# A change to a kernel

A Trainium2 kernel in raw Bass. Each change is traced through the code before it is run; then its result is given, and at the end why.

## The inputs

From the reference program:

~~~python
kernel_name = 'mk_adj_resnorm_d4_adj_r2_c87d3d'
~~~

The reference program's inputs, by name, type and shape:

~~~text
x: float32 [128, 64, 384]
adj: float32 [128, 64, 64]
L0_gnn_Wq: float32 [384, 384]
L0_gnn_Wk: float32 [384, 384]
L0_gnn_Wv: float32 [384, 384]
L0_gnn_bv: float32 [384]
L0_gnn_Wo: float32 [384, 384]
L0_gnn_bo: float32 [384]
L1_gnn_Wq: float32 [384, 384]
L1_gnn_bq: float32 [384]
L1_gnn_Wk: float32 [384, 384]
L1_gnn_bk: float32 [384]
L1_gnn_Wv: float32 [384, 384]
L1_gnn_bv: float32 [384]
L1_gnn_beta: float32 []
L2_gnn_Wl: float32 [2, 384, 384]
L2_gnn_bl: float32 [2, 384]
L2_gnn_Ws: float32 [2, 384, 384]
L2_gnn_bs: float32 [2, 384]
L2_gnn_Wr: float32 [2, 384, 384]
L2_gnn_br: float32 [2, 384]
L2_gnn_ln_w: float32 [2, 384]
L2_gnn_ln_b: float32 [2, 384]
L3_gnn_Wq: float32 [384, 384]
L3_gnn_Wk: float32 [384, 384]
L3_gnn_Wv: float32 [384, 384]
L3_gnn_bv: float32 [384]
L3_gnn_Wo: float32 [384, 384]
L3_gnn_bo: float32 [384]
~~~

## The kernel

This version passes the check below. Parts that the changes do not touch are left out, as marked.

~~~python
from contextlib import ExitStack
import concourse.bass as bass
from concourse import mybir
F32 = mybir.dt.float32
F32R = mybir.dt.float32r
ALU = mybir.AluOpType
ACT = mybir.ActivationFunctionType
AX = mybir.AxisListType
P = 128
NODES = 64
D = 384
KT = D // P
# ... lines 13 to 15 left out
UNITS = 4
# ... lines 17 to 22 left out
def counted(value):
    return not isinstance(value, int) or value > 0
def inside(index, count):
    return not isinstance(index, int) or 0 <= index < count
def over_groups(eng, groups, group, peeled=1):
    pairs = groups // 2
    for par in range(2):
        group(par, 0, par)
    with eng.Fori(1, pairs - peeled) as pair:
        for par in range(2):
            group(pair * 2 + par, pair, par)
    for pair in range(pairs - peeled, pairs):
        for par in range(2):
# ... lines 36 to 40 left out
class Shared:
    def __init__(self, nc, ctx, first_mat, first_rows):
        def sb(name, shape, dt=F32):
# ... lines 44 to 50 stand in the diff
        self.epsi = sb("epsi", [P, 1])
        self.v2 = [sb(f"v2{b}", [P, UNITS * GPU, PAIRS, 64]) for b in range(2)]
        self.even_odd = sb("even_odd", [P, 2])
        self.raw = [sb(f"raw{m}", [P, KT, D]) for m in range(4)]
# ... lines 55 to 60 stand in the diff
            nc.alloc_semaphore(x) for x in ("dve_turn", "act_x", "low_x", "dve_wt", "act_w", "dve_w"))
        self.s_raw = [nc.alloc_semaphore(f"s_raw{m}") for m in range(4)]
# ... lines 63 to 69 stand in the diff
                for j in parts:
# ... lines 71 to 73 left out
            def _(sp):
                first(sp, (0, 1))
            @block.scalar
            def _(act):
                first(act, (2, 3))
            @block.gpsimd
            def _(pool):
# ... lines 81 to 86 left out
                nc.gpsimd.affine_select(out=self.ident[:, :], in_=self.ones[:, :], compare_op=ALU.is_equal, fill=0.0,
                                        base=0, pattern=[[-1, P]], channel_multiplier=1).then_inc(c_const, 1)
                nc.gpsimd.memset(self.even_odd[:, :], 0.0).then_inc(c_heads, 1)
# ... lines 90 to 102 stand in the diff
            self.loads[m] += 16
# ... lines 104 to 113 left out
    def load(self, sp, mats, turned, free=None):
# ... lines 115 to 120 left out
        self.k, self.src_x, self.mats, self.turned, self.W = k, spread(src), mats, turned, W
        self.rows_base, self.w_base, self.wt_base = KT * 16 * k, 3 * KT * k, 3 * KT * turned_before
        self.tiles_turned, self.tiles_split = tiles_turned, tiles_split
class Pass:
    def __init__(self, nc, ctx, tag):
        self.nc, self.ctx, self.tag, self.sems = nc, ctx, tag, []
    def sb(self, name, shape, dt=F32):
        return self.ctx.enter_context(self.nc.sbuf_tensor(f"{self.tag}_{name}", shape, dt))
    def ps(self, name, shape):
        return self.ctx.enter_context(self.nc.psum_tensor(f"{self.tag}_{name}", shape, F32))
    def sem(self, name):
        self.sems.append(self.nc.alloc_semaphore(f"{self.tag}_{name}"))
        return self.sems[-1]
def attention_pass(nc, tag, src, dst, adj, me, row_bias_cols, scale, wo, bv, bo, beta, edge_factor, groups,
                   shared, nxt):
    units = groups * UNITS
# ... lines 137 to 139 left out
    with ExitStack() as ctx:
        a = Pass(nc, ctx, tag)
        W = me.W
        rb, wb = me.rows_base, me.w_base
# ... lines 144 to 148 left out
        betas = a.sb("betas", [P, 1])
# ... lines 150 to 155 stand in the diff
        qT = [a.sb(f"qT{b}", [P, KT, ROWS]) for b in range(2)]
        k2 = [a.sb(f"k2{b}", [P, KT, 2, ROWS]) for b in range(2)]
        v2, even_odd = shared.v2, shared.even_odd
# ... lines 159 to 164 left out
        oT = [a.sb(f"oT{b}", [P, 2, KT, P], F32R) for b in range(2)] if wo else None
        scaled = None if wo else [a.sb(f"scaled{b}", [P, D]) for b in range(2)]
# ... lines 167 to 173 stand in the diff
        ps_o = a.ps("ps_o", [P, 512])
        ps_y = a.ps("ps_y", [P, 512])
        ps_p = [a.ps(f"ps_p{b}", [P, 512]) for b in range(2)]
        s_small = a.sem("s_small")
        c_zero = a.sem("c_zero")
# ... lines 179 to 188 stand in the diff
        dve_m0, dve_rinv, dve_res, dve_bn, dve_mv, act_nm, ready_y = (
            a.sem(x) for x in ("dve_m0", "dve_rinv", "dve_res", "dve_bn", "dve_mv", "act_nm", "act_y" if wo else "dve_y"))
        pool_sub, pool_p, pool_ve, pool_rs, pool_v, pool_xr, pool_res = (
# ... lines 192 to 202 stand in the diff
            bank = BANKS[pos]
            while True:
                pos -= 1
                if pos < 0:
                    i, pos = i - 1, pos + len(AHEAD)
                if BANKS[pos] == bank:
# ... lines 209 to 216 stand in the diff
        @block.sync
        def _(sp):
            def rows_in(g, gpar):
                if not has_rows(g):
                    return
                if counted(rb + KT * (g - 1)):
                    sp.wait_ge(dve_turn, rb + KT * (g - 1))
# ... lines 224 to 229 stand in the diff
                shared.load_matrix(sp, 3, me.mats[3], False)
            sp.wait_ge(c_zero, 1)
# ... lines 232 to 268 left out
            rows(units - 1, groups - 1, 3)
# ... lines 270 to 277 stand in the diff
                if inside(n, units):
                    pool.wait_ge(dve_mv, n + 1)
                    nc.gpsimd.tensor_tensor(ln[b][:, 8:9], ln[b][:, 7:8], epst[:, :], ALU.add).then_inc(pool_ve, 1)
# ... lines 281 to 292 left out
            def add_rows(n, count, b):
                if not inside(n, units):
                    return
                pool.wait_ge(s_xr[b], 16 * (count + 1))
                pool.wait_ge(dve_o, n + 1)
                if counted(n - 1):
                    pool.wait_ge(ready_y, n - 1)
                nc.gpsimd.tensor_tensor(res[b][:, :], scaled[b][:, :], xr[b][:, :], ALU.add).then_inc(pool_res, 1)
            def rows_low(g, gpar, t):
                if not has_rows(g) or isinstance(g, int) and KT * g + t < me.tiles_split:
                    return
                pool.wait_ge(act_x, rb + KT * g + t + 1)
                nc.gpsimd.tensor_tensor(xT[gpar][:, 1, t, :], xF[gpar][:, t, :], xT[gpar][:, 0, t, :].bitcast(F32),
                                        ALU.subtract).then_inc(low_x, 1)
# ... lines 307 to 313 stand in the diff
            pool.wait_ge(s_small, 16 * n_small)
            def group(i, pair, par):
# ... lines 316 to 323 stand in the diff
                    nc.gpsimd.tensor_tensor(pr[b][:, :, :], sc[b][:, :, :],
                                            st[b][:, 0, :].unsqueeze(2).to_broadcast([P, HEADS, NODES]),
                                            ALU.subtract).then_inc(pool_sub, 1)
# ... lines 327 to 332 left out
                    nc.gpsimd.tensor_tensor(pr[b][:, :, :], pr[b][:, :, :],
# ... lines 334 to 339 stand in the diff
                else:
                    add_rows(n, n // 2, n % 2)
# ... lines 342 to 344 left out
        def _(pe):
            def output_weights():
                pe.wait_ge(s_raw[3], loaded[3])
                for t in range(KT):
                    if t == 2:
                        pe.wait_ge(dve_wo, 1)
                    for o in range(KT):
                        last = nc.tensor.transpose((ps_o, ps_y)[t % 2][:, o * P:(o + 1) * P],
# ... lines 353 to 372 stand in the diff
                            last = nc.tensor.matmul(bank[:, :D], rows[:, l, t, o * P:(o + 1) * P], W[2][:, r, t, :],
# ... lines 374 to 380 left out
                last.then_inc(pe_p, 1)
# ... lines 382 to 389 stand in the diff
                for t in range(KT):
# ... lines 391 to 435 left out
            def output(n, b):
                if not inside(n, units) or not wo:
                    return
                pe.wait_ge(act_o, n + 1)
                if counted(n):
                    pe.wait_ge(dve_res, n)
                pe.wait_ge(dve_o, n + 1)
                for c, (l, r) in enumerate(SPLIT):
                    for t in range(KT):
# ... lines 445 to 456 stand in the diff
                for pos in BETWEEN[s][c]:
                    ahead(i, par, pos)
            def group(i, pair, par):
# ... lines 460 to 465 stand in the diff
                    probs_T(n - 1, 1 - s % 2)
                    fill(i, par, s, 1)
                    if s < UNITS - 1:
                        scores_may(n + 1, i, s + 1)
                    else:
                        scores_may(n + 1, i + 1, 0)
                    output(n - 2, ps % 2)
                    fill(i, par, s, 2)
            scores_may(0, 0, 0)
            over_groups(pe, groups, group)
            values(units - 2, 1, UNITS - 2)
            probs_T(units - 1, 1)
            output(units - 2, 0)
# ... lines 479 to 481 left out
        def _(act):
            def weight_high(feed, step, bank):
                m, t = divmod(step, KT)
                if feed.turned:
                    act.wait_ge(dve_wt, feed.wt_base + step + 1)
                else:
                    act.wait_ge(s_raw[m], (loaded if feed is me else shared.loads)[m])
                got = bank[:, :D] if feed.turned else raw[m][:, t, :]
                nc.scalar.activation(feed.W[m][:, 0, t, :], got, ACT.Copy).then_inc(act_w, 1)
            def output_weight_high(t):
                act.wait_ge(pe_wo, t + 1)
                nc.scalar.activation(W[3][:, 0, t, :], (ps_o, ps_y)[t % 2][:, :D], ACT.Copy).then_inc(act_wo, 1)
            def rows_high(g, gpar, t):
                if not has_rows(g) or isinstance(g, int) and KT * g + t < me.tiles_split:
# ... lines 496 to 505 stand in the diff
                        if counted(UNITS * (g - 1)):
# ... lines 507 to 512 left out
                    else:
                        for j in range(2):
                            if row_bias_cols:
                                i = nc.scalar.activation(k2[gpar][:, o, j, :], bank[:, :], ACT.Identity,
                                                         bias=kbm[:, j, o:o + 1], scale=even_odd[:, j:j + 1])
# ... lines 518 to 524 stand in the diff
                        act.wait_ge(pe_o, UNITS * (g - 2) + u + 1)
                    for g2 in range(GPU):
                        for odd in range(2):
                            got = bank[g2 * NODES:(g2 + 1) * NODES, :D].rearrange("p (h o d) -> p h o d", o=2, d=32)
                            i = nc.scalar.activation(v2[gpar][64 * odd:64 * odd + 64, GPU * u + g2, :, 32 * odd:32 * odd + 32],
# ... lines 530 to 538 stand in the diff
            if me.k == 0:
                shared.load_matrix(act, 2, me.mats[2], True)
            for t in range(KT):
                rows_high(0, 0, t)
            if me.k == 0:
                for step in range(steps):
                    weight_high(me, step, w_bank(step))
# ... lines 546 to 557 stand in the diff
            def probs_T(n, b):
                if not inside(n, units):
# ... lines 560 to 579 left out
            def normed(n, count, b):
# ... lines 581 to 583 left out
                nc.scalar.activation(ln[b][:, 10:11], ln[b][:, 6:7], ACT.Copy, scale=-1.0).then_inc(act_nm, 1)
                act.wait_ge(pool_rs, n + 1)
# ... lines 586 to 593 stand in the diff
                for s in range(UNITS):
                    n = i * UNITS + s
# ... lines 596 to 614 stand in the diff
            probs_T(units - 1, 1)
# ... lines 616 to 620 left out
        def _(dve):
            nc.vector.memset(bvs[:, :, :], 0.0).then_inc(c_zero, 1)
            def weight_turned(feed, step, bank, banks):
                m, t = divmod(step, KT)
                if not feed.turned:
                    return
                dve.wait_ge(s_raw[m], (loaded if feed is me else shared.loads)[m])
                if step >= banks:
                    dve.wait_ge(dve_w, feed.w_base + step - banks + 1)
                nc.vector.transpose(bank[:, :D], blocks(raw[m])[:, :, 32 * t:32 * t + 32]).then_inc(dve_wt, 1)
            def weight_low(feed, step, bank):
                m, t = divmod(step, KT)
                dve.wait_ge(act_w, feed.w_base + step + 1)
                got = bank[:, :D] if feed.turned else raw[m][:, t, :]
                nc.vector.tensor_tensor(feed.W[m][:, 1, t, :], got, feed.W[m][:, 0, t, :].bitcast(F32),
                                        ALU.subtract).then_inc(dve_w, 1)
# ... lines 637 to 732 left out
            def normed(n, count, b):
                if not inside(n, units) or wo:
# ... lines 735 to 742 stand in the diff
                dve.wait_ge(s_small, 16 * n_small)
# ... lines 744 to 761 left out
            def group(i, pair, par):
                ni[0], pi[0] = i, pair
                for s in range(UNITS):
# ... lines 765 to 771 left out
                    if s == 2:
                        edges(i + 1, pair + (1 if par else 0), 1 - par)
# ... lines 774 to 788 stand in the diff
# ... lines 789 to 794 left out
def digcn_pass(nc, tag, dst, adj, me, row_biases, ln_scale, ln_shift, residual_src, groups, shared, nxt):
    units = groups * UNITS
    LEFT, RIGHT, SELF = range(3)
    adj_g = adj.rearrange("(i u p) k -> i p u k", u=UNITS, p=P)
    dst_n = dst.rearrange("(n p) d -> n p d", p=P)
    ends = residual_src is not None
    if ends:
        res_u = residual_src.rearrange("(i u p) d -> i u p d", u=UNITS, p=P)
    with ExitStack() as ctx:
        a = Pass(nc, ctx, tag)
        W = me.W
        rb, wb = me.rows_base, me.w_base
# ... lines 807 to 819 stand in the diff
        before = a.sb("before", [P, P])
# ... lines 821 to 823 left out
        dve_turn, act_x, pool_x = shared.dve_turn, shared.act_x, shared.low_x
        dve_wt, act_w, dve_w = shared.dve_wt, shared.act_w, shared.dve_w
# ... lines 826 to 831 left out
        diag = [a.sb(f"diag{b}", [P, UNITS]) for b in range(2)]
# ... lines 833 to 835 left out
        hs = [a.sb(f"hs{b}", [P, D]) for b in range(2)]
        c0 = [a.sb(f"c0{b}", [P, D]) for b in range(2)]
        c1 = [a.sb(f"c1{b}", [P, D]) for b in range(2)]
        c2 = [a.sb(f"c2{b}", [P, D]) for b in range(2)]
# ... lines 840 to 846 stand in the diff
        ps_a = a.ps("ps_a", [P, 512])
        products_all = ps_u[:, :UNITS * NODES].rearrange("p (u c) -> p u c", u=UNITS)
        ps_gain = a.ps("ps_gain", [P, 512])
        ps_shift = a.ps("ps_shift", [P, 512])
# ... lines 851 to 857 stand in the diff
            a.sem(x) for x in ("act_h", "act_e", "act_a", "act_z", "act_y"))
        dve_s, dve_u, dve_mx, dve_sum, dve_dsum, dve_deps, dve_rs, dve_wide, dve_pk, dve_dg = (
            a.sem(x) for x in ("dve_s", "dve_u", "dve_mx", "dve_sum", "dve_dsum", "dve_deps",
                               "dve_rs", "dve_wide", "dve_pk", "dve_dg"))
        dve_c, dve_bn, dve_mv, dve_g, dve_o, dve_bn2, dve_mv2 = (
            a.sem(x) for x in ("dve_c", "dve_bn", "dve_mv", "dve_g", "dve_o", "dve_bn2", "dve_mv2"))
# ... lines 864 to 871 stand in the diff
        def has_rows(g):
            return inside(g, groups + 2)
        UNIT_OF_STEP = (3, 4, 5, *range(units - 8, units - 2))
        def steps_at(i, s, later):
            if not isinstance(i, int):
                return ()
            return tuple(j for j, n in enumerate(UNIT_OF_STEP) if n + later == i * UNITS + s)
        block = ctx.enter_context(nc.Block())
        @block.sync
        def _(sp):
            def rows_in(g, gpar):
                if not has_rows(g):
                    return
                sp.wait_ge(dve_turn, rb + KT * (g - 1))
                for j in range(4):
# ... lines 887 to 897 stand in the diff
                    sp.dma_start(sides[half * NODES:(half + 1) * NODES, g, :],
                                 row_biases[m].to_broadcast([NODES, D])).then_inc(s_small, 16)
# ... lines 900 to 925 left out
            if ends:
                rows(units - 1, groups - 1, 3)
            store(units - 4, 0)
# ... lines 929 to 936 stand in the diff
                                    base=0, pattern=[[-1, P]], channel_multiplier=1).then_inc(c_mask, 1)
            nc.gpsimd.affine_select(out=before[:, :], in_=ones[:, :], compare_op=ALU.is_gt, fill=0.0,
# ... lines 939 to 971 left out
            def outer_norm(n, b):
                if inside(n, units) and ends:
                    rstd(n, b, epst, 17, dve_mv2, pool_ve2, pool_rs2)
                    nc.gpsimd.tensor_tensor(ln[b][:, 21:22], ln[b][:, 17:18], minus[:, :], ALU.mult).then_inc(pool_nb2, 1)
                    pool.wait_ge(pool_rs2, n + 1)
                    pool.wait_ge(pool_nb2, 2 * n + 1)
                    nc.gpsimd.tensor_tensor(ln[b][:, 21:22], ln[b][:, 21:22], ln[b][:, 20:21], ALU.mult).then_inc(pool_nb2, 1)
            def inner_norm(n, b):
                rstd(n, b, epsi, 6, dve_mv, pool_ve, pool_rs)
            def add_rows(n, count, b):
                if inside(n, units) and ends:
                    pool.wait_ge(s_xr[b], 16 * (count + 1))
                    pool.wait_ge(act_z, n + 1)
                    nc.gpsimd.tensor_tensor(c3[b][:, :], c3[b][:, :], xr[b][:, :], ALU.add).then_inc(pool_res, 1)
            def rows_low(g, gpar, tiles=range(KT)):
                if not has_rows(g):
                    return
                for t in tiles:
                    if isinstance(g, int) and KT * g + t < me.tiles_split:
                        continue
                    pool.wait_ge(act_x, rb + KT * g + t + 1)
                    nc.gpsimd.tensor_tensor(hT[gpar][:, 1, t, :], hF[gpar][:, t, :], hT[gpar][:, 0, t, :].bitcast(F32),
                                            ALU.subtract).then_inc(pool_x, 1)
# ... lines 995 to 1020 left out
# ... lines 1021 to 1030 stand in the diff
                if not inside(g, groups):
# ... lines 1032 to 1051 left out
            def project(n, i, gpar, s, m):
                if s == 0 and m == LEFT:
                    pe.wait_ge(act_x, rb + KT * (i + 1))
# ... lines 1055 to 1061 stand in the diff
                    pe.wait_ge(act_h, taken * (n - 1) + m + 1)
# ... lines 1063 to 1074 stand in the diff
                    return
# ... lines 1076 to 1086 left out
            def group(i, pair, par):
                for s in range(UNITS):
                    n = i * UNITS + s
                    if s:
                        ppar, ps, ga[0] = par, s - 1, i + 1
                    else:
# ... lines 1093 to 1102 stand in the diff
            ga[0] = groups
            context(units - 1, 1, UNITS - 1)
        @block.scalar
        def _(act):
            def weight_high(step):
                m, t = divmod(step, KT)
                act.wait_ge(dve_wt, nxt.wt_base + step + 1)
                nc.scalar.activation(nxt.W[m][:, 0, t, :], wt[step % 3][:, :], ACT.Copy).then_inc(act_w, 1)
            def rows_high(g, gpar, t):
                if not has_rows(g) or isinstance(g, int) and KT * g + t < me.tiles_split:
                    return
                act.wait_ge(dve_turn, rb + KT * g + t + 1)
                if counted(g - 1):
                    act.wait_ge(pe_h, 3 * UNITS * (g - 1))
                nc.scalar.activation(hT[gpar][:, 0, t, :], hF[gpar][:, t, :], ACT.Copy).then_inc(act_x, 1)
# ... lines 1118 to 1138 left out
            def relu(n, count, b):
# ... lines 1140 to 1142 left out
                if ends:
                    if counted(n - 1):
# ... lines 1145 to 1168 stand in the diff
                    left_right(n, b, LEFT)
# ... lines 1170 to 1177 left out
                    for step in steps_at(i, s, 1):
# ... lines 1179 to 1191 stand in the diff
            normed(units - 4, units // 2 - 2, 0)
# ... lines 1193 to 1198 left out
        def _(dve):
            def weight_turned(step):
                m, t = divmod(step, KT)
                dve.wait_ge(s_raw[m], shared.loads[m])
                if step >= 3:
                    dve.wait_ge(dve_w, nxt.w_base + step - 2)
                nc.vector.transpose(wt[step % 3][:, :], blocks(raw[m])[:, :, 32 * t:32 * t + 32]).then_inc(dve_wt, 1)
            def weight_low(step):
                m, t = divmod(step, KT)
                dve.wait_ge(act_w, nxt.w_base + step + 1)
                nc.vector.tensor_tensor(nxt.W[m][:, 1, t, :], wt[step % 3][:, :], nxt.W[m][:, 0, t, :].bitcast(F32),
                                        ALU.subtract).then_inc(dve_w, 1)
# ... lines 1211 to 1222 left out
            def attention(g, gpar, step):
# ... lines 1224 to 1254 left out
                else:
                    dve.wait_ge(pool_pick, g + 1)
                    nc.vector.tensor_reduce(st[:, 2, :], u6[:, :, :], AX.X, ALU.add).then_inc(dve_pk, 1)
# ... lines 1258 to 1264 stand in the diff
            def context(n, g, gpar, s):
                if not inside(n, units):
# ... lines 1267 to 1281 stand in the diff
                dve.wait_ge(dve_bn, n + 1)
# ... lines 1283 to 1295 left out
            def outer_stats(n, b):
# ... lines 1297 to 1299 left out
                nc.vector.bn_stats(ln[b][:, 11:17], c3[b][:, :]).then_inc(dve_bn2, 1)
# ... lines 1301 to 1308 stand in the diff
            for step in range(5):
                attention(0, 0, step)
            dve.wait_ge(s_small, 16 * n_small)
# ... lines 1312 to 1321 stand in the diff
                    n, b = i * UNITS + s, s % 2
# ... lines 1323 to 1351 left out
def graph_layers(nc, ins, out):
# ... lines 1353 to 1355 left out
    groups = x.shape[0] // ROWS
# ... lines 1357 to 1364 left out
    shared = Shared(nc, ctx, w0[0], x)
# ... lines 1366 to 1374 left out
    feeds[3].W = [between.enter_context(nc.sbuf_tensor(f"second{m}", [P, 2, KT, D], F32R)) for m in range(3)]
# ... lines 1376 to 1402 left out
~~~

## The check

Each version is built for the chip and then run in the instruction-level simulator with its race detector on. The run must end, and the outputs must be finite and agree with the reference within bounds. A version can fail by a data race, a semaphore race, a deadlock, NaN or inf, wrong values, a read of memory that it has not written, or a refusal by the build. The simulator fills memory that was never written with NaN and refuses most reads of bytes that still belong to an earlier tile. The race detector takes semaphore waits and drains, with what follows from them, as order. Queue order serves between TensorE's matmuls and transposes, except in the row-tile case below; on another engine it does not order a compute instruction's write after an earlier compute instruction's read, whatever the distance. It also counts as data races, when nothing orders them, two engines on one PSUM bank and 32-partition quadrant, reads included; two matmuls from different row tiles of one tiling mode into one bank and quadrant; and two Pool instructions in which different Q7 cores both read or both write the same 16 partitions, the cores being counted from each operand's start partition. A wait on an engine's compute instruction covers its earlier compute instructions. Most reads of SBUF or PSUM bytes last written under another tensor's name are refused, padding included.

## Change 1, to the kernel above

~~~diff
--- before.py
+++ after.py
@@ -44,7 +44,6 @@
             return ctx.enter_context(nc.sbuf_tensor(name, shape, dt))
         self.ones = sb("ones", [P, P])
         self.ident = sb("ident", [P, P])
-        self.pick = sb("pick", [P, P], F32R)
         self.mhalf = sb("mhalf", [P, 1])
         self.minus = sb("minus", [P, 1])
         self.epst = sb("epst", [P, 1])
@@ -55,6 +54,8 @@
         self.W = [sb(f"w{m}", [P, 2, KT, D], F32R) for m in range(4)]
         self.xa = [sb(f"xa{b}", [P, 4 * UNITS, D // 4]) for b in range(2)]
         self.xF = [sb(f"xF{b}", [P, KT, ROWS]) for b in range(2)]
+        self.yo = [sb(f"yo{b}", [P, D]) for b in range(2)]
+        self.s_out = [nc.alloc_semaphore(f"s_out{b}") for b in range(2)]
         self.xT = [sb(f"xT{b}", [P, 2, KT, ROWS], F32R) for b in range(2)]
         self.s_xa = [nc.alloc_semaphore(f"s_xa{b}") for b in range(2)]
         self.dve_turn, self.act_x, self.low_x, self.dve_wt, self.act_w, self.dve_w = (
@@ -63,7 +64,6 @@
         self.c_v2 = nc.alloc_semaphore("c_v2")
         self.loads = [0] * 4
         c_const = nc.alloc_semaphore("c_const")
-        c_pick = nc.alloc_semaphore("c_pick")
         c_heads = nc.alloc_semaphore("c_heads")
         with nc.Block() as block:
             def first(queue, parts):
@@ -90,13 +90,6 @@
                 pool.wait_ge(c_heads, 1)
                 for head in range(4):
                     nc.gpsimd.memset(self.even_odd[32 * head:32 * head + 32, head % 2:head % 2 + 1], 1.0).then_inc(c_heads, 1)
-            @block.vector
-            def _(dve):
-                nc.vector.memset(self.pick[:, :].bitcast(F32), 0.0).then_inc(c_pick, 1)
-                dve.wait_ge(c_pick, 1)
-                dve.wait_ge(c_const, 5)
-                for row in (0, 32):
-                    nc.vector.tensor_copy(self.pick[row:row + 1, :], self.ones[row:row + 1, :]).then_inc(c_const, 1)
     def load_matrix(self, queue, m, mat, turned, parts=range(4)):
         if m == 3:
             queue.dma_start(self.raw[m][:, :, :], mat.rearrange("(t p) n -> p t n", p=P)).then_inc(self.s_raw[m], 16)
@@ -150,6 +143,7 @@
         xa, xF, xT, s_xa = shared.xa, shared.xF, shared.xT, shared.s_xa
         dve_turn, act_x, low_x = shared.dve_turn, shared.act_x, shared.low_x
         dve_wt, act_w, dve_w = shared.dve_wt, shared.act_w, shared.dve_w
+        wt = [a.sb(f"wt{b}", [P, D]) for b in range(2)] if nxt and nxt.turned else None
         edge = [a.sb(f"edge{b}", [P, UNITS, NODES]) for b in range(2)]
         off = a.sb("off", [P, UNITS, NODES])
         sbias = [a.sb(f"sbias{b}", [P, UNITS, NODES]) for b in range(2)]
@@ -167,7 +161,8 @@
         xr = [a.sb(f"xr{b}", [P, D]) for b in range(2)]
         res = [a.sb(f"res{b}", [P, D]) for b in range(2)]
         ln = [a.sb(f"ln{b}", [P, 12]) for b in range(2)]
-        yo = [a.sb(f"yo{b}", [P, D]) for b in range(2)]
+        yo, s_out = shared.yo, shared.s_out
+        out_base = 16 * (units // 2) * me.k
         ps_s = a.ps("ps_s", [P, 2 * 512])
         logits = ps_s[:, 8:8 + HEADS * HEAD_STEP].rearrange("p (h x) -> p h x", x=HEAD_STEP)
         ps_t = a.ps("ps_t", [P, 2 * 512])
@@ -179,10 +174,10 @@
         pe_wo, act_wo, dve_wo = a.sem("pe_wo"), a.sem("act_wo"), a.sem("dve_wo")
         s_edge = [a.sem(f"s_edge{b}") for b in range(2)]
         s_xr = [a.sem(f"s_xr{b}") for b in range(2)]
-        s_out = [a.sem(f"s_out{b}") for b in range(2)]
         pe_p, pe_s, pe_t, pe_o, pe_y = (a.sem(x) for x in ("pe_p", "pe_s", "pe_t", "pe_o", "pe_y"))
         act_qk, act_v, act_e, act_pT, act_o = (
             a.sem(x) for x in ("act_qk", "act_v", "act_e", "act_pT", "act_o"))
+        act_first, act_k2 = a.sem("act_first"), [a.sem(f"act_k2{b}") for b in range(2)]
         dve_off, dve_bias, dve_kb, dve_sc, dve_mx, dve_mn, dve_sum, dve_inv, dve_o = (
             a.sem(x) for x in ("dve_off", "dve_bias", "dve_kb", "dve_sc", "dve_mx", "dve_mn",
                                "dve_sum", "dve_inv", "dve_o"))
@@ -192,11 +187,18 @@
             a.sem(x) for x in ("pool_sub", "pool_p", "pool_ve", "pool_rs", "pool_v", "pool_xr", "pool_res"))
         n_small = 2 + (bo is not None) + (2 if row_bias_cols else 0) + (beta is not None)
         steps = 3 * KT
-        AHEAD = (("q", 0), ("q", 1), ("q", 2), ("k", 0), ("k", 1), ("k", 2), ("v", 0), ("v", 1), ("v", 2), ("v", 3))
-        BETWEEN = (((), (0,), (1,)), ((), (2,), (3,)), ((4,), (5,), (6,)), ((7,), (8,), (9,)))
+        AHEAD = (("v", 0), ("v", 1), ("v", 2), ("v", 3), ("q", 0), ("q", 1), ("q", 2), ("k", 0), ("k", 1), ("k", 2))
+        BETWEEN = (((0,), (1,), (2,)), ((3,), (), (4,)), ((5,), (6,), (7,)), ((), (8,), (9,)))
+        AT_FIRST = range(4, len(AHEAD))
         BANKS = (0, 1) * 5 if wo else (0, 1, 2, 0, 1, 2, 0, 1, 2, 1)
-        def exists(i):
-            return inside(i + 1, groups)
+        def exists(i, pos):
+            return inside(i if AHEAD[pos][0] == "v" else i + 1, groups)
+        def made(i, pos):
+            return len(AHEAD) * i + pos + 1 + len(AT_FIRST)
+        def turned_by_now(g):
+            return made(g, 3)
+        def dead(m):
+            return made(groups - 1, 3) if m == 2 else made(groups - 2, 6 + 3 * m)
         def bank_of(pos):
             return (*ps_p, ps_y)[BANKS[pos]]
         def user_before(i, pos):
@@ -209,8 +211,10 @@
                     return i, AHEAD[pos]
         def w_bank(step):
             return (ps_s, ps_t)[step % 2][:, step % 4 // 2 * 512:step % 4 // 2 * 512 + 512]
-        def next_bank(step):
-            return (*ps_p, ps_y)[step % 3][:, :]
+        def steps_at(i, s, later):
+            if not nxt or not isinstance(i, int):
+                return ()
+            return tuple(j for j in range(steps) if units - 6 + j // 2 + later == i * UNITS + s)
         def has_rows(g):
             return inside(g, groups + (2 if nxt else 0))
         block = ctx.enter_context(nc.Block())
@@ -224,6 +228,9 @@
                 for j in range(4):
                     part = nxt.src_x[g - groups, j] if isinstance(g, int) and g >= groups else me.src_x[g, j]
                     sp.dma_start(xa[gpar][32 * j:32 * j + 32, :, :], part).then_inc(s_xa[gpar], 16)
+            for b in range(2):
+                if out_base:
+                    sp.wait_ge(s_out[b], out_base)
             if me.k == 0:
                 shared.load_matrix(sp, 1, me.mats[1], True)
                 rows_in(1, 1)
@@ -270,8 +277,9 @@
             store(units - 3, groups - 1, 1)
             store(units - 2, groups - 1, 2)
             store(units - 1, groups - 1, 3)
-            for b in range(2):
-                sp.wait_ge(s_out[b], 16 * (units // 2))
+            if nxt is None:
+                for b in range(2):
+                    sp.wait_ge(s_out[b], out_base + 16 * (units // 2))
         @block.gpsimd
         def _(pool):
             def rstd(n, b):
@@ -307,7 +315,7 @@
             for g in range(2):
                 if me.k == 0 and g == 0:
                     nc.gpsimd.memset(v2[g][:, :, :, :], 0.0).then_inc(shared.c_v2, 1)
-                for t in range(KT):
+                for t in range(KT - g):
                     rows_low(g, g, t)
                 if me.k == 0 and g == 1:
                     nc.gpsimd.memset(v2[g][:, :, :, :], 0.0).then_inc(shared.c_v2, 1)
@@ -316,8 +324,10 @@
                 for s in range(UNITS):
                     n, b = i * UNITS + s, s % 2
                     rstd(n - 3, 1 - b)
-                    for t in ((), (), (0, 1), (2,))[s]:
-                        rows_low(i + 2, par, t)
+                    if s >= 2:
+                        rows_low(i + 2, par, s - 2)
+                    if s == 0:
+                        rows_low(i + 1, 1 - par, 2)
                     pool.wait_ge(dve_mx, n + 1)
                     if counted(2 * (n - 1)):
                         pool.wait_ge(pe_t, 2 * (n - 1))
@@ -334,6 +344,7 @@
                                             st[b][:, 5, :].unsqueeze(2).to_broadcast([P, HEADS, NODES]),
                                             ALU.mult).then_inc(pool_p, 1)
             over_groups(pool, groups, group)
+            rows_low(groups + 1, 1, 2)
             for n in (units - 2, units - 1):
                 if wo:
                     output_bias(n, n // 2, n % 2)
@@ -353,20 +364,23 @@
                                                    raw[3][:, o, t * P:(t + 1) * P], ident[:, :])
                     last.then_inc(pe_wo, 1)
             def ahead(i, par, pos):
-                if not exists(i):
+                if not exists(i, pos):
                     return
                 bank = bank_of(pos)
                 at, (kind, o) = user_before(i, pos)
                 if kind == "v":
-                    if counted(UNITS * (at + 1) + o + 1):
-                        pe.wait_ge(act_v, UNITS * (at + 1) + o + 1)
+                    if counted(UNITS * at + o + 1):
+                        pe.wait_ge(act_v, UNITS * at + o + 1)
                 else:
-                    if counted(6 * (at + 1) + (3 if kind == "k" else 0) + o + 1):
-                        pe.wait_ge(act_qk, 6 * (at + 1) + (3 if kind == "k" else 0) + o + 1)
+                    if (kind, o) != AHEAD[-1] and counted(5 * (at + 1) + (3 if kind == "k" else 0) + o + 1):
+                        pe.wait_ge(act_qk, 5 * (at + 1) + (3 if kind == "k" else 0) + o + 1)
                 kind, o = AHEAD[pos]
-                pe.wait_ge(act_x, rb + KT * (i + 2))
-                pe.wait_ge(low_x, rb + KT * (i + 2))
-                rows = xT[1 - par]
+                if kind == "q" and o == 0:
+                    pe.wait_ge(act_x, rb + KT * (i + 2))
+                    pe.wait_ge(low_x, rb + KT * (i + 2))
+                rows = xT[par] if kind == "v" else xT[1 - par]
+                if isinstance(i, int) and (i, o) == (0 if kind == "v" else -1, 0):
+                    pe.wait_ge(dve_w, wb + KT * ("qkv".index(kind) + 1))
                 if kind == "v":
                     for c, (l, r) in enumerate(SPLIT):
                         for t in range(KT):
@@ -382,8 +396,6 @@
             def scores_may(n, i, s):
                 if not inside(n, units):
                     return
-                if s == 0:
-                    pe.wait_ge(act_qk, 6 * (i + 1))
                 if counted(n):
                     pe.wait_ge(dve_sc, n)
             def scores(n, par, s):
@@ -445,12 +457,8 @@
                         last = nc.tensor.matmul(ps_y[:, :D], oT[b][:, l, t, :], W[3][:, r, t, :],
                                                 start=c + t == 0, stop=c == 2 and t == KT - 1)
                 last.then_inc(pe_y, 1)
-            for pos in range(len(AHEAD)):
-                if pos in (0, 3, 6):
-                    pe.wait_ge(dve_w, wb + pos + KT)
+            for pos in AT_FIRST:
                 ahead(-1, 1, pos)
-                if pos in (2, 5):
-                    pe.wait_ge(dve_w, wb + 3 * KT)
             if wo:
                 output_weights()
             def fill(i, par, s, c):
@@ -460,6 +468,12 @@
                 for s in range(UNITS):
                     n = i * UNITS + s
                     ppar, ps = (par, s - 2) if s >= 2 else (1 - par, s + 2)
+                    if s == 0:
+                        pe.wait_ge(dve_w, wb + steps)
+                        if isinstance(i, int) and i < 2:
+                            pe.wait_ge(act_first, i + 1)
+                        else:
+                            pe.wait_ge(act_k2[par], pair)
                     scores(n, par, s)
                     values(n - 2, ppar, ps)
                     fill(i, par, s, 0)
@@ -496,10 +510,10 @@
                     return
                 act.wait_ge(dve_turn, rb + KT * g + t + 1)
                 if counted(g - 1):
-                    act.wait_ge(pe_p, 10 * (g - 1))
+                    act.wait_ge(pe_p, turned_by_now(g - 2))
                 nc.scalar.activation(xT[gpar][:, 0, t, :], xF[gpar][:, t, :], ACT.Copy).then_inc(act_x, 1)
             def taken(g, gpar, idx, bank):
-                act.wait_ge(pe_p, 10 * g + idx + 1)
+                act.wait_ge(pe_p, made(g - 1, 4 + idx) if idx < 6 else made(g, idx - 6))
                 if idx < 6:
                     m, o = divmod(idx, 3)
                     if inside(g - 2, groups):
@@ -518,7 +532,10 @@
                             else:
                                 i = nc.scalar.activation(k2[gpar][:, o, j, :], bank[:, :], ACT.Copy,
                                                          scale=even_odd[:, j:j + 1])
-                    i.then_inc(act_qk, 1)
+                    if idx < 5:
+                        i.then_inc(act_qk, 1)
+                    else:
+                        i.then_inc(act_first if isinstance(g, int) and g < 2 else act_k2[gpar], 1)
                 else:
                     u = idx - 6
                     if counted(UNITS * (g - 2) + u + 1):
@@ -530,9 +547,14 @@
                                                      got[:, :, odd, :], ACT.Copy)
                     i.then_inc(act_v, 1)
             def ahead(i, par, pos):
-                if exists(i):
+                if exists(i, pos):
                     kind, o = AHEAD[pos]
-                    taken(i + 1, 1 - par, {"q": 0, "k": 3, "v": 6}[kind] + o, bank_of(pos))
+                    if me.k == 0 and kind == "v" and o == 0 and isinstance(i, int) and i < 2:
+                        act.wait_ge(shared.c_v2, i + 1)
+                    if kind == "v":
+                        taken(i, par, 6 + o, bank_of(pos))
+                    else:
+                        taken(i + 1, 1 - par, {"q": 0, "k": 3}[kind] + o, bank_of(pos))
             def fill(i, par, s, c):
                 for pos in BETWEEN[s][c]:
                     ahead(i, par, pos)
@@ -546,12 +568,10 @@
             if row_bias_cols:
                 act.wait_ge(s_small, 16 * n_small)
                 act.wait_ge(dve_kb, 2)
-            for pos in range(len(AHEAD)):
-                if me.k == 0 and pos == 6:
-                    act.wait_ge(shared.c_v2, 2)
+            for pos in AT_FIRST:
                 ahead(-1, 1, pos)
-                if pos in (2, 3, 4):
-                    rows_high(1, 1, pos - 2)
+                if pos in (6, 7, 8):
+                    rows_high(1, 1, pos - 6)
             if wo:
                 for t in range(KT):
                     output_weight_high(t)
@@ -586,8 +606,8 @@
                 act.wait_ge(act_nm, 2 * n + 1)
                 nc.scalar.activation(ln[b][:, 11:12], ln[b][:, 10:11], ACT.Copy, scale=ln[b][:, 9:10]).then_inc(act_nm, 1)
                 act.wait_ge(act_nm, 2 * n + 2)
-                if counted(16 * count):
-                    act.wait_ge(s_out[b], 16 * count)
+                if counted(out_base + 16 * count):
+                    act.wait_ge(s_out[b], out_base + 16 * count)
                 nc.scalar.activation(yo[b][:, :], res[b][:, :], ACT.Identity, bias=ln[b][:, 11:12],
                                      scale=ln[b][:, 9:10]).then_inc(ready_y, 1)
             def group(i, pair, par):
@@ -596,19 +616,18 @@
                     values(n - 2, s % 2)
                     fill(i, par, s, 0)
                     probs_T(n - 1, (s - 1) % 2)
-                    if s < 2:
+                    if not BETWEEN[s][0]:
                         fill(i, par, s, 1)
                         exp(n, s % 2)
                     else:
                         exp(n, s % 2)
                         fill(i, par, s, 1)
                     normed(n - 3, pair * 4 + 2 * par + (s - 3) // 2, 1 - s % 2)
-                    if nxt and s and isinstance(i, int) and i == groups - 1:
-                        act.wait_ge(pe_p, 10 * groups)
-                        for step in range(KT * (s - 1), KT * s):
-                            weight_high(nxt, step, next_bank(step))
-                    for t in ((), (0, 1), (2,), ())[s]:
-                        rows_high(i + 2, par, t)
+                    for step in steps_at(i, s, 1):
+                        act.wait_ge(pe_p, dead(step // KT))
+                        weight_high(nxt, step, wt and wt[step % 2])
+                    if s:
+                        rows_high(i + 2, par, s - 1)
                     fill(i, par, s, 2)
             over_groups(act, groups, group)
             values(units - 2, 0)
@@ -735,8 +754,8 @@
                     return
                 dve.wait_ge(pool_rs, n + 1)
                 dve.wait_ge(dve_mv, n + 1)
-                if counted(16 * count):
-                    dve.wait_ge(s_out[b], 16 * count)
+                if counted(out_base + 16 * count):
+                    dve.wait_ge(s_out[b], out_base + 16 * count)
                 nc.vector.tensor_scalar(yo[b][:, :], res[b][:, :], ln[b][:, 6:7], ln[b][:, 9:10], ALU.subtract,
                                         ALU.mult).then_inc(ready_y, 1)
             if row_bias_cols or beta is not None:
@@ -774,15 +793,10 @@
                     softmax_sum(n, s)
                     for t in ((0, 1), (2,), (), ())[s]:
                         rows_turned(i + 2, par, t)
-                    if nxt and isinstance(i, int) and i == groups - 1:
-                        if s:
-                            for step in range(KT * (s - 1), KT * s):
-                                weight_low(nxt, step, next_bank(step))
-                        else:
-                            dve.wait_ge(act_v, units)
-                        if s < 3:
-                            for step in range(KT * s, KT * (s + 1)):
-                                weight_turned(nxt, step, next_bank(step), 3)
+                    for step in steps_at(i, s, 1):
+                        weight_low(nxt, step, wt and wt[step % 2])
+                    for step in steps_at(i, s, 0):
+                        weight_turned(nxt, step, wt and wt[step % 2], 2)
             over_groups(dve, groups, group)
             low_part(units - 2, 0)
             for n in (units - 3, units - 2, units - 1):
@@ -807,13 +821,7 @@
         ident, ones, raw, s_raw = shared.ident, shared.ones, shared.raw, shared.s_raw
         mhalf, minus, epst, epsi = shared.mhalf, shared.minus, shared.epst, shared.epsi
         loaded = list(shared.loads)
-        own = None if ends else a.sb("own", [P, D])
-        if ends:
-            pick = shared.pick
-            brow = a.sb("brow", [P, D])
-            bround = a.sb("bround", [P, D], F32R)
-            bias = a.sb("bias", [P, D], F32R)
-            c_zero, c_row = a.sem("c_zero"), a.sem("c_row")
+        own = a.sb("own", [P, D])
         sides = a.sb("sides", [P, GPU, D])
         wt = [a.sb(f"wt{b}", [P, D]) for b in range(3)]
         after = a.sb("after", [P, P])
@@ -840,7 +848,8 @@
         ln = [a.sb(f"ln{b}", [P, 22]) for b in range(2)]
         xr = [a.sb(f"xr{b}", [P, D]) for b in range(2)]
         c3 = [a.sb(f"c3{b}", [P, D]) for b in range(2)]
-        yo = [a.sb(f"yo{b}", [P, D]) for b in range(2)]
+        yo, s_out = shared.yo, shared.s_out
+        out_base = 16 * (units // 2) * me.k
         ps_h = [a.ps(f"ps_h{m}", [P, 512]) for m in range(3)]
         ps_c = a.ps("ps_c", [P, 512])
         ps_u = a.ps("ps_u", [P, 512])
@@ -851,7 +860,6 @@
         held = ps_gain[:, D:].rearrange("p (j c) -> p j c", j=2)
         s_edge = [a.sem(f"s_edge{b}") for b in range(2)]
         s_xr = [a.sem(f"s_xr{b}") for b in range(2)]
-        s_out = [a.sem(f"s_out{b}") for b in range(2)]
         s_small, c_mask, c_held = a.sem("s_small"), a.sem("c_mask"), a.sem("c_held")
         pe_h, pe_u, pe_a, pe_c = (a.sem(x) for x in ("pe_h", "pe_u", "pe_a", "pe_c"))
         act_h, act_e, act_a, act_z, act_y = (
@@ -864,8 +872,8 @@
         pool_h, pool_d, pool_pick, pool_ve, pool_rs, pool_res, pool_ve2, pool_rs2, pool_nb2 = (
             a.sem(x) for x in ("pool_h", "pool_d", "pool_pick", "pool_ve", "pool_rs", "pool_res", "pool_ve2", "pool_rs2",
                                "pool_nb2"))
-        n_small = (2 if ends else 1) + 4 + 2
-        taken = 3 if ends else 2
+        n_small = 1 + 4 + 2
+        taken = 2
         steps = 3 * KT
         masks = 7
         items = {LEFT: 0, RIGHT: 1, SELF: 2}
@@ -887,11 +895,9 @@
                     part = nxt.src_x[g - groups, j] if isinstance(g, int) and g >= groups else me.src_x[g, j]
                     sp.dma_start(xa[gpar][32 * j:32 * j + 32, :, :], part).then_inc(s_xa[gpar], 16)
             sp.dma_start(edge[0][:, :, :], adj_g[0]).then_inc(s_edge[0], 16)
-            if ends:
-                for row in (0, 32):
-                    sp.dma_start(brow[row:row + 1, :], row_biases[SELF]).then_inc(s_small, 16)
-            else:
-                sp.dma_start(own[:, :], row_biases[SELF].to_broadcast([P, D])).then_inc(s_small, 16)
+            for b in range(2):
+                sp.wait_ge(s_out[b], out_base)
+            sp.dma_start(own[:, :], row_biases[SELF].to_broadcast([P, D])).then_inc(s_small, 16)
             for g in range(GPU):
                 for m in (LEFT, RIGHT):
                     half = (g + m) % 2
@@ -929,8 +935,6 @@
             store(units - 3, 1)
             store(units - 2, 2)
             store(units - 1, 3)
-            for b in range(2):
-                sp.wait_ge(s_out[b], 16 * (units // 2))
         @block.gpsimd
         def _(pool):
             nc.gpsimd.affine_select(out=after[:, :], in_=ones[:, :], compare_op=ALU.is_gt, fill=0.0,
@@ -1021,10 +1025,11 @@
             outer_norm(units - 4, 0)
             add_rows(units - 3, units // 2 - 2, 1)
             inner_norm(units - 1, 1)
+            add_rows(units - 2, units // 2 - 1, 0)
             outer_norm(units - 3, 1)
-            for n in (units - 2, units - 1):
-                add_rows(n, units // 2 - 1, n % 2)
-                outer_norm(n, n % 2)
+            add_rows(units - 1, units // 2 - 1, 1)
+            outer_norm(units - 2, 0)
+            outer_norm(units - 1, 1)
         @block.tensor
         def _(pe):
             def products(g, gpar):
@@ -1055,7 +1060,7 @@
                     pe.wait_ge(pool_x, rb + KT * (i + 1))
                 if isinstance(n, int) and n == 0:
                     pe.wait_ge(dve_w, wb + KT * (m + 1))
-                if m == SELF and not ends:
+                if m == SELF:
                     if counted(n):
                         pe.wait_ge(dve_s, n)
                 elif counted(taken * (n - 1) + m + 1):
@@ -1063,12 +1068,7 @@
                 for c, (l, r) in enumerate(SPLIT):
                     for t in range(KT):
                         last = nc.tensor.matmul(ps_h[m][:, :D], hT[gpar][:, l, t, s * P:(s + 1) * P], W[m][:, r, t, :],
-                                                start=c + t == 0,
-                                                stop=not (ends and m == SELF) and c == 2 and t == KT - 1)
-                if ends and m == SELF:
-                    if isinstance(n, int) and n == 0:
-                        pe.wait_ge(c_row, 3)
-                    last = nc.tensor.matmul(ps_h[m][:, :D], pick[:, :], bias[:, :], start=False, stop=True)
+                                                start=c + t == 0, stop=c == 2 and t == KT - 1)
                 last.then_inc(pe_h, 1)
             def context(n, gpar, s):
                 if not inside(n, units):
@@ -1093,10 +1093,10 @@
                         ppar, ps, ga[0] = 1 - par, UNITS - 1, i
                     project(n, i, par, s, LEFT)
                     project(n, i, par, s, RIGHT)
-                    project(n, i, par, s, SELF)
                     context(n - 1, ppar, ps)
                     if s == 1:
                         products(i + 1, 1 - par)
+                    project(n, i, par, s, SELF)
                     if s == 0:
                         attention_T(i)
             over_groups(pe, groups, group)
@@ -1145,24 +1145,19 @@
                         act.wait_ge(act_y, n - 1)
                     nc.scalar.activation(c3[b][:, :], c2[b][:, :], ACT.Relu).then_inc(act_z, 1)
                 else:
-                    if counted(16 * count):
-                        act.wait_ge(s_out[b], 16 * count)
+                    if counted(out_base + 16 * count):
+                        act.wait_ge(s_out[b], out_base + 16 * count)
                     nc.scalar.activation(yo[b][:, :], c2[b][:, :], ACT.Relu).then_inc(act_y, 1)
             def normed(n, count, b):
                 if inside(n, units) and ends:
                     act.wait_ge(pool_nb2, 2 * (n + 1))
-                    if counted(16 * count):
-                        act.wait_ge(s_out[b], 16 * count)
+                    if counted(out_base + 16 * count):
+                        act.wait_ge(s_out[b], out_base + 16 * count)
                     nc.scalar.activation(yo[b][:, :], c3[b][:, :], ACT.Identity, bias=ln[b][:, 21:22],
                                          scale=ln[b][:, 20:21]).then_inc(act_y, 1)
             for t in range(KT):
                 rows_high(0, 0, t)
             attention(0, 0, 1)
-            if ends:
-                act.wait_ge(s_small, 16 * n_small)
-                act.wait_ge(c_zero, 1)
-                nc.scalar.activation(bias[0:1, :], brow[0:1, :], ACT.Copy).then_inc(c_row, 1)
-                nc.scalar.activation(bround[32:33, :], brow[32:33, :], ACT.Copy).then_inc(c_row, 1)
             def group(i, pair, par):
                 for s in range(UNITS):
                     n, b = i * UNITS + s, s % 2
@@ -1179,13 +1174,6 @@
                         weight_high(step)
                     normed(n - 4, pair * 4 + 2 * par + s // 2 - 2, b)
                     relu(n - 2, pair * 4 + 2 * par + s // 2 - 1, b)
-                    if ends:
-                        act.wait_ge(pe_h, 3 * n + 3)
-                        act.wait_ge(dve_dg, i + 1)
-                        if counted(n - 1):
-                            act.wait_ge(dve_c, n - 1)
-                        nc.scalar.activation(hs[b][:, :], ps_h[SELF][:, :D], ACT.Copy,
-                                             scale=diag[par][:, s:s + 1]).then_inc(act_h, 1)
                     if s == 0:
                         attention(i, par, 2)
             over_groups(act, groups, group)
@@ -1258,7 +1246,7 @@
                     dve.wait_ge(dve_pk, g + 1)
                     nc.vector.tensor_tensor(diag[gpar][:, :], st[:, 2, :], st[:, 5, :], ALU.mult).then_inc(dve_dg, 1)
             def itself(n, b):
-                if ends or not inside(n, units):
+                if not inside(n, units):
                     return
                 dve.wait_ge(pe_h, 3 * n + 3)
                 nc.vector.tensor_tensor(hs[b][:, :], ps_h[SELF][:, :D], own[:, :], ALU.add).then_inc(dve_s, 1)
@@ -1267,15 +1255,10 @@
                     return
                 b = s % 2
                 dve.wait_ge(pe_c, n + 1)
-                if not ends:
-                    dve.wait_ge(dve_s, n + 1)
-                    dve.wait_ge(dve_dg, g + 1)
-                if ends:
-                    dve.wait_ge(act_h, 3 * (n + 1))
-                    nc.vector.tensor_tensor(c0[b][:, :], ps_c[:, :D], hs[b][:, :], ALU.add).then_inc(dve_c, 1)
-                else:
-                    nc.vector.scalar_tensor_tensor(out=c0[b][:, :], in0=hs[b][:, :], scalar=diag[gpar][:, s:s + 1],
-                                                   in1=ps_c[:, :D], op0=ALU.mult, op1=ALU.add).then_inc(dve_c, 1)
+                dve.wait_ge(dve_s, n + 1)
+                dve.wait_ge(dve_dg, g + 1)
+                nc.vector.scalar_tensor_tensor(out=c0[b][:, :], in0=hs[b][:, :], scalar=diag[gpar][:, s:s + 1],
+                                               in1=ps_c[:, :D], op0=ALU.mult, op1=ALU.add).then_inc(dve_c, 1)
                 dve.wait_ge(dve_c, n + 1)
                 nc.vector.bn_stats(ln[b][:, 0:6], c0[b][:, :]).then_inc(dve_bn, 1)
                 dve.wait_ge(s_small, 16)
@@ -1301,8 +1284,6 @@
                 dve.wait_ge(s_small, 16)
                 dve.wait_ge(dve_bn2, n + 1)
                 nc.vector.bn_aggr(ln[b][:, 17:19], ln[b][:, 11:17]).then_inc(dve_mv2, 1)
-            if ends:
-                nc.vector.memset(bias[:, :].bitcast(F32), 0.0).then_inc(c_zero, 1)
             dve.wait_ge(c_mask, masks)
             nc.vector.tensor_copy(held, halves[:, :, :]).then_inc(c_held, 1)
             dve.wait_ge(c_held, 1)
@@ -1312,10 +1293,6 @@
             nc.vector.tensor_copy(ps_gain[:, :D], wt[0][:, :]).then_inc(c_held, 1)
             nc.vector.tensor_copy(ps_shift[:, :D], wt[1][:, :]).then_inc(c_held, 1)
             dve.wait_ge(c_held, 3)
-            if ends:
-                dve.wait_ge(c_row, 2)
-                nc.vector.tensor_tensor(bias[32:33, :], brow[32:33, :], bround[32:33, :].bitcast(F32),
-                                        ALU.subtract).then_inc(c_row, 1)
             def group(i, pair, par):
                 pi[0] = pair
                 for s in range(UNITS):
~~~

### Trace

1. Hunks in order.
- Shared: `pick`, `c_pick` and the DVE block go; `yo[2]`, `s_out[2]` come in.
- attention_pass:
  - Storage and semaphores: `wt[2]` [P,D] if `nxt.turned`; `out_base`; `act_first`, `act_k2[2]`.
  - Schedule helpers: AHEAD puts v first, with new BETWEEN; `made`, `dead`, `steps_at`.
  - SP waits on `out_base` at the start, and at the end only without `nxt`.
  - Pool `rows_low` moves t=2 to the next group. PE `ahead` gets new counts and the wait in `group`. ACT `taken`, `rows_high`, `weight_high` and DVE weight steps move.
- digcn_pass: the matmul bias (`brow`, `bias`, `pick`) goes and `own` serves both forms; `taken` is 2, `n_small` 7; SELF moves after context and products; the Pool tail is reordered; `s_out` is shared.

2. Does removing `pick` leave a waiter? The printed waiter on `c_const` 5 was in the removed block, and its two increments go with it. The `pick` matmul in digcn goes too. Lines 81-86 are left out. Nothing printed needs 7 on `c_const`.

3. `pe_p` counts. `made(i,pos)` = 10i+pos+7. In the prologue, i=-1, pos 4 gives 1 and pos 9 gives 6. Group 0 v0 gives 7, v3 10, q0 11, k2 16. The last group has only v by `exists`, ending at 10*groups. `taken` waits `made(g-1,4+idx)` for q/k and `made(g,idx-6)` for v; g=0, idx=0 gives 1, and v0 of g=0 gives 7. The counts agree.

4. PSUM reuse in `ahead`, wo form, banks alternating 0,1.
- v0 of group i follows k1 of at=i-1: `5*(at+1)+3+o+1` = 5i+5. `act_qk` now rises 5 per group (k2 is excluded), so k1 of rows i is exactly 5(i+1).
- v1 follows k2, whose wait is skipped; the group-start wait must cover it.
- q0 follows v2: 4i+3. Right.

Other form: v0 follows q2, v1 follows k2, v2 follows k1, v3 follows v0, q0 follows v1, k2 follows k0. Only k2 relies on the group start there too. In the prologue the v counts for at=-1 are 0 or below (not `counted`).

5. Does the group-start wait really name that k2? Prologue k2 has g=0, so `act_first` becomes 1; group 0 waits 1. Group 0 makes g=1: `act_first` 2; group 1 waits 2. Group 1 makes g=2: `act_k2[0]` 1; group 2 (pair 1, par 0) waits `act_k2[0]` 1. Group 2 makes g=3: `act_k2[1]` 1; group 3 waits 1. In the loop a symbolic g is at least 3, so the split by `isinstance` agrees on both sides. The wait stands before `scores` and v1, which covers qT, k2 and the bank.

6. Can v arrive too late for `values`? Its waits (391-435) are left out. On ACT, v0..v2 come in s=0 and v3 in s=1 fill 0, before `probs_T(4i)` in s=1; PE uses `values(4i)` in s=2. Any wait on the evacuated probabilities follows v3 in ACT's queue. `v2[gpar]` overwriting is held by `pe_o` at `UNITS*(g-2)+u+1`. Zeroing: ACT waits `c_v2` i+1 at v0 of groups 0 and 1, and Pool's memset of `v2[1]` needs only rows_high(1) t=0,1, issued in the ACT prologue. No cycle.

7. Rows. v(i) reads `xT[par]` in group i, so rows i+2 may be written only after v3. `rows_high` waits `turned_by_now(g-2)` = made(i,3), and PE reaches v3 in s=1 fill 0. Pool writes the low half after `act_x`, so it inherits that. Low t=2 of g=i+1 runs in group i, s=0; PE needs `low_x >= rb+KT*(i+2)` at q0, s=1 fill 2. Start: Pool does g=1 t=0,1, then group 0 s=0 does t=2. End: `rows_low(groups+1,1,2)` follows the loop. No tile is missed or doubled, and `low_x` keeps its order.

8. First weights: q waits wb+3, k wb+6, v at i=0 wb+9. `w_bank` sits in ps_s/ps_t; PE waits `wb+steps` before `scores(0)`. The removed waits at pos 2 and 5 are thereby replaced.

9. Next weights. `steps_at` turns steps 0,1 at n=units-6 up to 8 at units-2, and splits one unit later. All lie in the peeled last pair, so i is an int. `weight_turned` with banks 2 waits dve_w step-1, so step j-2 is finished before `wt[j%2]` is rewritten; ACT's read precedes that low part by `act_w`. `dead`: m=0 is q2 of groups-2 (s=2), used at s=3; m=1 is k2 of groups-2, used from the last group's s=0; m=2 is v3 of the last group (s=1), used at s=2. Each holds before W is overwritten. Untransposed feeds take `raw`, and `wt and ...` yields None harmlessly. Where SP loads `nxt.mats` (232-268) is left out; the earlier start depends on it, and nothing printed shows a late load.

10. Shared `yo`/`s_out`. Each pass stores units//2 per buffer, so pass k starts from 16*(units//2)*k. The first write of `yo[b]` waits `out_base+0`, so the previous pass's last store has ended. SP in both passes waits `out_base` before DMAs that could read the new DRAM rows; only the `edge` input goes before it in digcn. A store still in flight at a pass's end reads a buffer that stays allocated. The last pass waits for all. One store per buffer is in flight, so no other increment fills the count.

11. digcn bias. `own` is loaded, 1+4+2 DMAs give `n_small` 7, and DVE waits for all before the loop. `itself` waits pe_h 3n+3; PE's next SELF waits `dve_s` n+1. LEFT and RIGHT wait `2*(n-1)+m+1`, matching two ACT takers. `scalar_tensor_tensor` has one PSUM tensor and an SBUF scalar: legal, since the Trainium skill's PSUM page allows VectorE one PSUM tensor input. `dve_s` and `dve_dg` are waited.

12. SELF after context: DVE `itself(n)` now also awaits PE context(n-1), which needs the ps_c reader of n-2 and ACT's takes of n-1; neither needs `itself(n)`. `products` waits lie in left-out lines. `pe_h` still counts 3n+1..3n+3.

13. Pool tail: `add_rows(units-2)` now precedes `outer_norm(units-3)`. It needs relu(units-2), whose c3 wait is act_y units-3, i.e. normed(units-4), fed by `outer_norm(units-4)` earlier. ACT's loop order is normed(n-4) then relu(n-2), and the tail begins with normed(units-4). relu(units-1) needs normed(units-3), whose outer_norm precedes `add_rows(units-1)`. No cycle unless the left-out tail departs from that order.

14. Space: attention gains 3072-512 = 2560 bytes per partition, digcn falls; the total cannot be formed.

15. Forecast: no fault in the printed lines. The riskiest moved access is ACT and DVE overwriting `nxt.W[m]` inside the pass, closed by `act.wait_ge(pe_p, dead(step // KT))`. Remaining doubt lies in the unseen load timing and space. The version is expected to pass.

Verdict before the run: it passes the check (chance of passing: 79 in 100).

### Result

The version passed the check. It also gave the right result on a Trainium2 chip.

## Why change 1 passed

A near version deadlocked:

~~~text
DeadlockException: Deadlock detected!
simulate(): machine quiescent with 10 timeline(s) still parked — deadlock:
  Core 0: PE waits for ACT, ACT waits for PE.
  The program has branches, so an instruction said to be still to come may never run.
  Core 0: PE is stuck at I-1177 (EventSemaphore, just before kernel.py:458): l0_act_qk (Sem131) is 11 and must be >= 12. ACT I-2959 (Activation, kernel.py:531) would add 1, but comes 1 instruction after I-2958, where ACT is stuck; 24 more instructions would add to it.
[cut]
~~~

From that version to this one (the hunks that bear on the fault; 2 others are left out):

~~~diff
--- before.py
+++ after.py
@@ -178,4 +178,5 @@
         act_qk, act_v, act_e, act_pT, act_o = (
             a.sem(x) for x in ("act_qk", "act_v", "act_e", "act_pT", "act_o"))
+        act_first, act_k2 = a.sem("act_first"), [a.sem(f"act_k2{b}") for b in range(2)]
         dve_off, dve_bias, dve_kb, dve_sc, dve_mx, dve_mn, dve_sum, dve_inv, dve_o = (
             a.sem(x) for x in ("dve_off", "dve_bias", "dve_kb", "dve_sc", "dve_mx", "dve_mn",
@@ -396,6 +397,4 @@
                 if not inside(n, units):
                     return
-                if s == 0:
-                    pe.wait_ge(act_qk, 6 * (i + 1))
                 if counted(n):
                     pe.wait_ge(dve_sc, n)
@@ -470,4 +469,10 @@
                     n = i * UNITS + s
                     ppar, ps = (par, s - 2) if s >= 2 else (1 - par, s + 2)
+                    if s == 0:
+                        pe.wait_ge(dve_w, wb + steps)
+                        if isinstance(i, int) and i < 2:
+                            pe.wait_ge(act_first, i + 1)
+                        else:
+                            pe.wait_ge(act_k2[par], pair)
                     scores(n, par, s)
                     values(n - 2, ppar, ps)
@@ -475,13 +480,10 @@
                     probs_T(n - 1, 1 - s % 2)
                     fill(i, par, s, 1)
-                    following = (n + 1, i, s + 1) if s < UNITS - 1 else (n + 1, i + 1, 0)
-                    if wo:
-                        scores_may(*following)
-                        output(n - 2, ps % 2)
-                        fill(i, par, s, 2)
+                    if s < UNITS - 1:
+                        scores_may(n + 1, i, s + 1)
                     else:
-                        fill(i, par, s, 2)
-                        pe.wait_ge(dve_w, wb + steps)
-                        scores_may(*following)
+                        scores_may(n + 1, i + 1, 0)
+                    output(n - 2, ps % 2)
+                    fill(i, par, s, 2)
             scores_may(0, 0, 0)
             over_groups(pe, groups, group)
@@ -531,5 +533,8 @@
                                 i = nc.scalar.activation(k2[gpar][:, o, j, :], bank[:, :], ACT.Copy,
                                                          scale=even_odd[:, j:j + 1])
-                    i.then_inc(act_qk, 1)
+                    if idx < 5:
+                        i.then_inc(act_qk, 1)
+                    else:
+                        i.then_inc(act_first if isinstance(g, int) and g < 2 else act_k2[gpar], 1)
                 else:
                     u = idx - 6
~~~

The easiest place to break was the wait for the last k tile, `("k", 2)`, now last in AHEAD at pos 9 and issued by `fill(i, par, 3, 2)`. PE must issue that matmul before it waits for ACT to take it.

The near version's `wo` branch ran `scores_may(*following)` before `output` and `fill(i, par, s, 2)`. With i=0 and s=3, `scores_may` waited for `act_qk` at 6*(0+2)=12. The prologue and group 0 through k1 give 6+5=11. The twelfth comes from the second k2 activation, I-2959. ACT stands one instruction earlier at I-2958, the first k2 activation, where `taken` has it wait for the pe_p of the matmul behind PE's own wait. The message prints 11 against 12 and names PE and ACT waiting for each other.

The passing version drops that wait from `scores_may`. It waits at the next group's `if s == 0:`, after `fill(i, par, 3, 2)`, on `act_first` or `act_k2[par]`, which only the k2 activation raises.

In the kernel before change 1 k2 was pos 5, issued at s=2, so the same early wait was safe. The rule, that an engine must not wait on what its own later instruction enables, follows from the code; the message confirms it.

The trace in hindsight. Step 5 decided it: "The wait stands before `scores` and v1". Its counts for groups 0 to 3 recount correctly. It never asked whether PE had issued k2 before that wait. The fill of s=3 precedes the next group's start, so it has.

Step 14 is false as stated: "attention gains 3072-512 = 2560 bytes" holds only where `nxt.turned` creates `wt`. Elsewhere `yo` merely moves to Shared and the change is -512.

Steps 6, 9, 12 and 13 leaned on left-out lines (probability waits, SP loads, context waits, the ACT tail). The pass settles those doubts and space for the simulator and build, and the chip run gave a right result.

To carry over. When a reordered schedule moves a tile to the end of a group, check that the producing engine issues it before any wait of its own that needs the consumer's increment for that tile, in each branch of the code.
